# A change to a kernel

A Trainium2 kernel in raw Bass. Each change is traced through the code before it is run; then its result is given, and at the end why.

## The inputs

From the reference program:

~~~python
kernel_name = 'mk_xattn_ffn_d1_seqx_r2_3bedf5'
~~~

The reference program's inputs, by name, type and shape:

~~~text
x: float32 [4, 2048, 512]
ctx_1024: float32 [4, 154, 512]
L0_xattn_Wq: float32 [512, 1024]
L0_xattn_Wkv: float32 [512, 2048]
L0_xattn_Wout: float32 [1024, 512]
L0_xattn_bout: float32 [512]
L0_ffn_w1: float32 [2048, 512]
L0_ffn_b1: float32 [2048]
L0_ffn_w2: float32 [512, 2048]
L0_ffn_b2: float32 [512]
L0_ffn_gamma: float32 [512]
L0_ffn_beta: float32 [512]
~~~

## The kernel

This version passes the check below.

~~~python
import concourse.bass as bass
from concourse import mybir
from contextlib import ExitStack
FP32 = mybir.dt.float32
BF16 = mybir.dt.bfloat16
I16 = mybir.dt.int16
ALU = mybir.AluOpType
ACT = mybir.ActivationFunctionType
AX = mybir.AxisListType
P = 128
B, S, D = 4, 2048, 512
HID = 2048
KV = 154
INNER = 1024
T = B * S // P
KD, KH, KI = D // P, HID // P, INNER // P
HALF = HID // 2
BODY = 8
TURNS = T // BODY
TAIL = KV - P
NB = B * (TAIL + 1)
WELEMS = HID * D
EPS = 1e-5
QMAX = 127.0
OFFSET = 2 ** 14
ROUND = 1.5 * 2 ** 23
MAGIC = ROUND + OFFSET
def block_program(nc, x, ctxT, wvT, wout, bout, w1T, b1, w2T, b2, gamma, beta, out, tail_rows):
    es = ExitStack()
    with es:
        def sb(name, shape, dt=FP32):
            return es.enter_context(nc.sbuf_tensor(name, shape, dt))
        def ps(name, shape, dt=FP32):
            return es.enter_context(nc.psum_tensor(name, shape, dt))
        def sem(name):
            return es.enter_context(nc.semaphore(name))
        w1q = sb("w1q", [P, KD, HID], BF16)
        w2q = sb("w2q", [P, KH, D], BF16)
        gamma_b = sb("gamma_b", [P, D])
        beta_b = sb("beta_b", [P, D])
        b2_b = sb("b2_b", [P, D])
        bout_b = sb("bout_b", [P, D])
        b1_b = sb("b1_b", [P, HID])
        attn = sb("attn", [P, 4 * B, D])
        ident = sb("ident", [P, P], BF16)
        x1 = sb("x1", [P, 8, D])
        xb = sb("xb", [P, 8, D])
        hx = sb("hx", [P, 4, D])
        xqT = sb("xqT", [P, 2, KD, P], BF16)
        hid = sb("hid", [P, 2, HID])
        hround = sb("hround", [P, 2, HID])
        hqT = sb("hqT", [P, 2, KH, P], BF16)
        y = sb("y", [P, 4, D])
        stat6 = sb("stat6", [P, 8, 6])
        mv = sb("mv", [P, 8, 2])
        var_e = sb("var_e", [P, 8])
        rstd = sb("rstd", [P, 8])
        xmax = sb("xmax", [P, 8])
        xstep = sb("xstep", [P, 8])
        xscale = sb("xscale", [P, 8])
        xdeq = sb("xdeq", [P, 8])
        hmax = sb("hmax", [P, 8])
        hstep = sb("hstep", [P, 8])
        hscale = sb("hscale", [P, 8])
        hdeq = sb("hdeq", [P, 8])
        neg_half = sb("neg_half", [P, 1])
        flat = xb[:, 2:8, :].rearrange("p r n -> p (r n)")
        ctx = flat[:, 0:KD * B * KV].rearrange("p (k n) -> p k n", k=KD)
        ctx_tail = flat[:, KD * B * KV:KD * (B * KV + NB)]\
            .rearrange("p (k n) -> p k n", k=KD)
        raw = sb("raw", [P, 2 * KI, D])
        wv_raw, wout_raw = raw[:, 0:KI, :], raw[:, KI:2 * KI, :]
        w2_raw = raw[:, :, :].rearrange("p k n -> p (k n)")
        w1_raw = [hid, hround]
        wvo = hqT[:, :, :, :].rearrange("p a k n -> p (a k n)").bitcast(FP32)\
            .rearrange("p (k n) -> p k n", k=KD)
        tail_out = y[0:NB, 0, :]
        pick_mean = y[0:NB, 1, 0:P]
        wpart = sb("wpart", [P, 2, 16])
        wsum = sb("wsum", [P, 2])
        wmean = sb("wmean", [P, 2])
        wscale = sb("wscale", [P, 2])
        ones = sb("ones", [P, P])
        p_ffn1 = ps("p_ffn1", [P, HID])
        p_hT = ps("p_hT", [P, KH, P], BF16)
        p_xT = ps("p_xT", [P, KD, 2 * P], BF16)
        p_y = ps("p_y", [P, D])
        p_mean = p_xT[:, :, :].rearrange("p k n -> p (k n)").bitcast(FP32)
        p_wsum = p_hT[:, :, :].rearrange("p k n -> p (k n)").bitcast(FP32)
        ins_loaded = [sem(f"ins_loaded{i}") for i in range(KI)]
        ctx_loaded = sem("ctx_loaded")
        w1_loaded = [sem(f"w1_loaded{k}") for k in range(2)]
        w2_loaded = [sem(f"w2_loaded{k}") for k in range(4)]
        vec_loaded = sem("vec_loaded")
        b1_loaded = sem("b1_loaded")
        ones_set, ident_set = sem("ones_set"), sem("ident_set")
        wvo_done, wvo_copied = sem("wvo_done"), sem("wvo_copied")
        ctx_means, tail_gathered = sem("ctx_means"), sem("tail_gathered")
        attn_done, attn_copied = sem("attn_done"), sem("attn_copied")
        mean_done, mean_copied = sem("mean_done"), sem("mean_copied")
        pick_set = sem("pick_set")
        tail_stored = sem("tail_stored")
        attn_spread = [sem(f"attn_spread{b}") for b in range(B)]
        wparts_done = [sem(f"wparts_done{j}") for j in range(2)]
        wsum_done = [sem(f"wsum_done{j}") for j in range(2)]
        wtotal_done = [sem(f"wtotal_done{j}") for j in range(2)]
        wmean_done = [sem(f"wmean_done{j}") for j in range(2)]
        wscale_done = [sem(f"wscale_done{j}") for j in range(2)]
        wround_done = [sem(f"wround_done{j}") for j in range(2)]
        wclip_done = [sem(f"wclip_done{j}") for j in range(2)]
        wround_dve = [sem(f"wround_dve{j}") for j in range(2)]
        wclip_dve = [sem(f"wclip_dve{j}") for j in range(2)]
        wq_ready = [sem(f"wq_ready{j}") for j in range(2)]
        x_loaded = [sem(f"x_loaded{r}") for r in range(8)]
        x1_ready, xb_ready = sem("x1_ready"), sem("xb_ready")
        bn_done, stats_ready = sem("bn_done"), sem("stats_ready")
        var_e_done, rstd_ready = sem("var_e_done"), sem("rstd_ready")
        xstd_done, xgamma_done, xnormed = sem("xstd_done"), sem("xgamma_done"), sem("xnormed")
        xmax_done, xstep_done, xscale_ready = sem("xmax_done"), sem("xstep_done"), sem("xscale_ready")
        xdeq_ready, xround_done = sem("xdeq_ready"), sem("xround_done")
        xT_done, xqT_ready = sem("xT_done"), sem("xqT_ready")
        ffn1_done, bias_done, gelu_done = sem("ffn1_done"), sem("bias_done"), sem("gelu_done")
        hmax_done, hstep_done, hscale_ready = sem("hmax_done"), sem("hstep_done"), sem("hscale_ready")
        hdeq_ready, hround_done = sem("hdeq_ready"), sem("hround_done")
        hT_done, hqT_ready = sem("hT_done"), sem("hqT_ready")
        ffn2_done, y_ready = sem("ffn2_done"), sem("y_ready")
        y_stored = [sem(f"y_stored{r}") for r in range(4)]
        def col(t, c):
            return t[:, c % 8:c % 8 + 1]
        def live(i, c, ahead):
            return not isinstance(i, int) or 0 <= BODY * i + c + ahead < T
        def run(eng, step, before=None):
            for c in range(BODY):
                if before and c in before:
                    before[c]()
                step(0, c)
            with eng.Fori(1, TURNS - 1) as i:
                for c in range(BODY):
                    step(i, c)
            for c in range(BODY):
                step(TURNS - 1, c)
            for c in range(3):
                step(TURNS, c)
        def w_piece(j, n):
            return w1_raw[n // 2][:, n % 2, :] if j == 0 else w2_raw[:, n * HID:(n + 1) * HID]
        def wq_piece(j, n):
            return w1q[:, n, :] if j == 0 else w2q[:, 4 * n:4 * n + 4, :].rearrange("p k n -> p (k n)")
        block = es.enter_context(nc.Block())
        @block.sync
        def _(sp):
            def load_x(t):
                sp.dma_start(x1[:, t, :], x[t * P:(t + 1) * P, :]).then_inc(x_loaded[t], 16)
            for k in range(KI):
                sp.dma_start(wv_raw[:, k, :], wvT[k * P:(k + 1) * P, :]).then_inc(ins_loaded[k], 16)
            sp.dma_start(bout_b[:, :], bout.partition_broadcast(P)).then_inc(vec_loaded, 16)
            for k in range(2):
                for h in range(2):
                    sp.dma_start(w1_raw[k][:, h, :], w1T[(2 * k + h) * P:(2 * k + h + 1) * P, :])\
                        .then_inc(w1_loaded[k], 16)
            for v, t in ((gamma_b, gamma), (beta_b, beta), (b2_b, b2)):
                sp.dma_start(v[:, :], t.partition_broadcast(P)).then_inc(vec_loaded, 16)
            for t in range(6):
                load_x(t)
            def load_w2(k):
                sp.dma_start(raw[:, 4 * k:4 * k + 4, :],
                             w2T[k * 4 * P:(k + 1) * 4 * P, :].rearrange("(k p) n -> p k n", p=P))\
                    .then_inc(w2_loaded[k], 16)
            def spread_tail(b):
                mean = tail_rows[B * TAIL + b, :]
                sp.dma_start(attn[0:TAIL, 4 * b + 1, :], tail_rows[b * TAIL:(b + 1) * TAIL, :])\
                    .then_inc(attn_spread[b], 16)
                sp.dma_start(attn[TAIL:P, 4 * b + 1, :], mean.partition_broadcast(P - TAIL))\
                    .then_inc(attn_spread[b], 16)
                for r in ((2, 3) if b else (3,)):
                    sp.dma_start(attn[:, 4 * b + r, :], mean.partition_broadcast(P))\
                        .then_inc(attn_spread[b], 16)
            sp.wait_ge(wvo_done, 4)
            load_w2(0)
            load_w2(1)
            sp.wait_ge(attn_copied, 1)
            sp.dma_start(tail_rows, tail_out).then_inc(tail_stored, 16)
            load_w2(2)
            sp.wait_ge(tail_stored, 16)
            spread_tail(0)
            load_w2(3)
            load_x(6)
            load_x(7)
            sp.dma_start(b1_b[:, :], b1.partition_broadcast(P)).then_inc(b1_loaded, 16)
            for b in range(1, B):
                spread_tail(b)
            def step(i, c):
                s = BODY * i + c
                if live(i, c, 8):
                    sp.wait_ge(xb_ready, s + 1)
                    sp.dma_start(x1[:, c, :], x[bass.ds((s + 8) * P, P), :]).then_inc(x_loaded[c], 16)
                if live(i, c, -3):
                    sp.wait_ge(y_ready, s - 2)
                    sp.dma_start(out[bass.ds((s - 3) * P, P), :], y[:, (c - 3) % 4, :])\
                        .then_inc(y_stored[(c - 3) % 4], 16)
            run(sp, step)
            for r in range(4):
                sp.wait_ge(y_stored[r], 16 * (T // 4))
        @block.gpsimd
        def _(pool):
            pool.memset(ones[:, :], 1.0).then_inc(ones_set, 1)
            pool.memset(neg_half[:, :], -0.5).then_inc(ones_set, 1)
            pool.memset(ident[:, :], 0.0).then_inc(ident_set, 1)
            pool.wait_ge(ident_set, 1)
            pool.affine_select(out=ident[:, :], in_=ident[:, :], compare_op=ALU.not_equal, fill=1.0,
                               base=0, pattern=[[-1, P]], channel_multiplier=1).then_inc(ident_set, 1)
            pool.memset(pick_mean, 0.0).then_inc(pick_set, 1)
            pool.wait_ge(pick_set, 1)
            pool.affine_select(out=pick_mean, in_=pick_mean, compare_op=ALU.not_equal, fill=1.0,
                               base=-(B * TAIL), pattern=[[0, P]], channel_multiplier=1).then_inc(pick_set, 1)
            def add_attention(i, c):
                tok, r = (i, c + 2) if c + 2 < BODY else (i + 1, c + 2 - BODY)
                if isinstance(tok, int):
                    tok = tok % TURNS
                at = 2 * tok + r if r < 2 else 4 * (tok // 2) + 2
                if isinstance(tok, int):
                    a = attn[:, at, :]
                else:
                    a = attn[:, bass.ds(at, 1), :].rearrange("p a n -> p (a n)")
                pool.tensor_tensor(x1[:, c, :], x1[:, c, :], a, ALU.add).then_inc(x1_ready, 1)
            def factor(t, c):
                pool.tensor_scalar(col(var_e, c), mv[:, c % 8, 1:2], 1.0 + EPS, EPS * EPS,
                                   ALU.mult, ALU.add).then_inc(var_e_done, 1)
                pool.wait_ge(var_e_done, t + 1)
                pool.tensor_tensor(col(rstd, c), col(var_e, c), neg_half[:, :], ALU.pow)\
                    .then_inc(rstd_ready, 1)
            def affine(t, c):
                h = hx[:, c % 4, :]
                pool.wait_ge(xstd_done, t + 1)
                pool.tensor_tensor(h, h, gamma_b[:, :], ALU.mult).then_inc(xgamma_done, 1)
                pool.wait_ge(xgamma_done, t + 1)
                pool.tensor_tensor(h, h, beta_b[:, :], ALU.add).then_inc(xnormed, 1)
            def round_h(t, c):
                pool.wait_ge(xscale_ready, t + 1)
                pool.tensor_tensor(col(xdeq, c), col(xstep, c), wmean[:, 0:1], ALU.mult)\
                    .then_inc(xdeq_ready, 1)
                h = hx[:, c % 4, :]
                pool.tensor_scalar(h, h, col(xscale, c), MAGIC, ALU.mult, ALU.add)\
                    .then_inc(xround_done, 1)
            def add_b2(t, c, slot_used):
                pool.wait_ge(xstd_done, t + 1)
                if slot_used:
                    pool.wait_ge(y_ready, t - 7)
                pool.tensor_tensor(xb[:, c % 8, :], x1[:, c % 8, :], b2_b[:, :], ALU.add)\
                    .then_inc(xb_ready, 1)
            def first_sum(t):
                pool.wait_ge(x_loaded[t], 16)
                add_attention(0, t)
            def first_factor(t):
                pool.wait_ge(stats_ready, t + 1)
                factor(t, t)
            pool.wait_ge(ones_set, 2)
            pool.wait_ge(mean_copied, 1)
            first_sum(0)
            first_sum(1)
            first_factor(0)
            pool.wait_ge(vec_loaded, 64)
            affine(0, 0)
            first_factor(1)
            pool.wait_ge(wmean_done[0], 1)
            round_h(0, 0)
            affine(1, 1)
            first_sum(2)
            round_h(1, 1)
            first_sum(3)
            first_factor(2)
            affine(2, 2)
            first_sum(4)
            first_factor(3)
            add_b2(0, 0, False)
            first_sum(5)
            add_b2(1, 1, False)
            def step(i, c):
                s = BODY * i + c
                if live(i, c, 1) and live(i, c, -1):
                    round_h(s + 1, c + 1)
                n, r = i + (c + 6) // BODY, (c + 6) % BODY
                if live(i, c, -2):
                    pool.wait_ge(hstep_done, s - 1)
                    if not live(i, c, -3):
                        pool.wait_ge(wmean_done[1], 1)
                if live(i, c, 6):
                    pool.wait_ge(x_loaded[r], 16 * (n + 1))
                if live(i, c, 4):
                    pool.wait_ge(stats_ready, s + 5)
                if live(i, c, -2):
                    pool.tensor_tensor(col(hdeq, c - 2), col(hstep, c - 2), wmean[:, 1:2], ALU.mult)\
                        .then_inc(hdeq_ready, 1)
                if live(i, c, 6):
                    add_attention(n, r)
                if live(i, c, 4):
                    factor(s + 4, c + 4)
                if live(i, c, 2):
                    add_b2(s + 2, c + 2, live(i, c, -6))
                if live(i, c, 3):
                    affine(s + 3, c + 3)
            def rest_of_attention():
                pool.wait_ge(attn_copied, 1 + B)
                for b in range(B):
                    pool.wait_ge(attn_spread[b], 64 if b else 48)
            before = {0: lambda: pool.wait_ge(attn_copied, 1 + B),
                      1: rest_of_attention}
            run(pool, step, before)
        @block.scalar
        def _(act):
            for k in range(KI):
                act.dma_start(wout_raw[:, k, :], wout[k * P:(k + 1) * P, :]).then_inc(ins_loaded[k], 16)
            act.dma_start(ctx[:, :, :], ctxT.rearrange("(k p) n -> p k n", p=P)).then_inc(ctx_loaded, 16)
            for m in range(KD):
                act.wait_ge(wvo_done, m + 1)
                nc.scalar.activation(wvo[:, m, :], p_ffn1[:, m * D:(m + 1) * D], ACT.Copy)\
                    .then_inc(wvo_copied, 1)
            def round_weights(j):
                act.wait_ge(wscale_done[j], 1)
                for n in range(2):
                    w = w_piece(j, n)
                    nc.scalar.activation(w, w, ACT.Copy, scale=wscale[:, j:j + 1], bias=ROUND)\
                        .then_inc(wround_done[j], 1)
            def put_out(j, n):
                act.wait_ge(wclip_done[j], n + 1)
                nc.scalar.activation(wq_piece(j, n), w_piece(j, n), ACT.Copy, bias=-ROUND)\
                    .then_inc(wq_ready[j], 1)
            def evac_x(t, c):
                act.wait_ge(xT_done, t + 1)
                nc.scalar.activation(xqT[:, c % 2, :, :], p_xT[:, :, 0:P].bitcast(I16),
                                     ACT.Copy, bias=-float(OFFSET)).then_inc(xqT_ready, 1)
            round_weights(0)
            put_out(0, 0)
            act.wait_ge(mean_done, 1)
            nc.scalar.activation(attn[:, 2, :], p_mean, ACT.Copy).then_inc(mean_copied, 1)
            put_out(0, 1)
            for n in range(8):
                if n % 2 == 0:
                    act.wait_ge(w2_loaded[n // 2], 16)
                if n >= 1:
                    act.wait_ge(wparts_done[1], n)
                nc.scalar.activation(y[:, 2:4, :], raw[:, 2 * n:2 * n + 2, :], ACT.Abs,
                                     accum_out=wpart[:, 1, n:n + 1]).then_inc(wparts_done[1], 1)
                if n == 6:
                    evac_x(0, 0)
            round_weights(1)
            def step(i, c):
                s = BODY * i + c
                if live(i, c, -2):
                    for h in range(2):
                        act.wait_ge(hT_done, 2 * (s - 2) + h + 1)
                        if h == 0 and live(i, c, -4):
                            act.wait_ge(ffn2_done, s - 3)
                        nc.scalar.activation(hqT[:, c % 2, 8 * h:8 * h + 8, :],
                                             p_hT[:, 8 * h:8 * h + 8, :].bitcast(I16),
                                             ACT.Copy, bias=-float(OFFSET)).then_inc(hqT_ready, 1)
                if live(i, c, -1):
                    act.wait_ge(hscale_ready, s)
                    if live(i, c, -3):
                        act.wait_ge(hT_done, 2 * (s - 2))
                    nc.scalar.activation(hround[:, (c - 1) % 2, :], hid[:, (c - 1) % 2, :], ACT.Copy,
                                         scale=col(hscale, c - 1), bias=MAGIC).then_inc(hround_done, 1)
                if live(i, c, 0):
                    act.wait_ge(bias_done, 2 * s + 1)
                    g = hid[:, c % 2, 0:HALF]
                    nc.scalar.activation(g, g, ACT.Gelu).then_inc(gelu_done, 1)
                if live(i, c, 1):
                    if live(i, c, -1):
                        act.wait_ge(ffn1_done, 2 * s)
                    evac_x(s + 1, c + 1)
                if live(i, c, 0):
                    act.wait_ge(bias_done, 2 * s + 2)
                    g = hid[:, c % 2, HALF:HID]
                    nc.scalar.activation(g, g, ACT.Gelu).then_inc(gelu_done, 1)
            def finish_w2():
                for n in range(2):
                    put_out(1, n)
            run(act, step, {1: finish_w2})
        @block.vector
        def _(dve):
            dve.wait_ge(ctx_loaded, 16)
            for b in range(B):
                nc.vector.tensor_reduce(ctx_tail[:, :, B * TAIL + b], ctx[:, :, b * KV:(b + 1) * KV], AX.X, ALU.add)\
                    .then_inc(ctx_means, 1)
                nc.vector.tensor_copy(ctx_tail[:, :, b * TAIL:(b + 1) * TAIL],
                                      ctx[:, :, b * KV + P:(b + 1) * KV]).then_inc(tail_gathered, 1)
            dve.wait_ge(ctx_means, B)
            nc.vector.tensor_scalar(ctx_tail[:, :, B * TAIL:NB], ctx_tail[:, :, B * TAIL:NB],
                                    1.0 / KV, None, ALU.mult).then_inc(tail_gathered, 1)
            def mean(j, parts):
                dve.wait_ge(wparts_done[j], parts)
                nc.vector.tensor_reduce(wsum[:, j:j + 1], wpart[:, j, 0:parts], AX.X, ALU.add)\
                    .then_inc(wsum_done[j], 1)
                dve.wait_ge(wtotal_done[j], 1)
                nc.vector.tensor_scalar(wmean[:, j:j + 1], p_wsum[:, j * D:j * D + 1], 1.0 / WELEMS, EPS,
                                        ALU.mult, ALU.max).then_inc(wmean_done[j], 1)
                dve.wait_ge(wmean_done[j], 1)
                nc.vector.reciprocal(wscale[:, j:j + 1], wmean[:, j:j + 1]).then_inc(wscale_done[j], 1)
            def round_weights(j):
                dve.wait_ge(wscale_done[j], 1)
                for n in (2, 3):
                    w = w_piece(j, n)
                    nc.vector.tensor_scalar(w, w, wscale[:, j:j + 1], ROUND, ALU.mult, ALU.add)\
                        .then_inc(wround_dve[j], 1)
            def clip(j, n):
                if n < 2:
                    dve.wait_ge(wround_done[j], n + 1)
                else:
                    dve.wait_ge(wround_dve[j], n - 1)
                w = w_piece(j, n)
                nc.vector.tensor_scalar(w, w, ROUND - 1.0, ROUND + 1.0, ALU.max, ALU.min)\
                    .then_inc(wclip_done[j] if n < 2 else wclip_dve[j], 1)
            def put_out(j, n):
                dve.wait_ge(wclip_dve[j], n - 1)
                nc.vector.tensor_scalar(wq_piece(j, n), w_piece(j, n), -ROUND, None, ALU.add)\
                    .then_inc(wq_ready[j], 1)
            for k in range(2):
                dve.wait_ge(w1_loaded[k], 32)
                nc.vector.tensor_reduce(wpart[:, 0, 8 * k:8 * k + 8],
                                        w1_raw[k][:, :, :].rearrange("p h (a n) -> p (h a) n", n=D),
                                        AX.X, ALU.add, apply_absolute_value=True).then_inc(wparts_done[0], 8)
            mean(0, 16)
            round_weights(0)
            clip(0, 0)
            dve.wait_ge(vec_loaded, 16)
            dve.wait_ge(attn_done, 1)
            nc.vector.tensor_tensor(tail_out, p_y[0:NB, :], bout_b[0:NB, :], ALU.add).then_inc(attn_copied, 1)
            def attn_rows(b):
                dve.wait_ge(attn_done, b + 2)
                nc.vector.tensor_tensor(attn[:, 4 * b, :], p_ffn1[:, b * D:(b + 1) * D], bout_b[:, :], ALU.add)\
                    .then_inc(attn_copied, 1)
            def standardise(t, c):
                nc.vector.tensor_scalar(hx[:, c % 4, :], x1[:, c % 8, :],
                                        mv[:, c % 8, 0:1], col(rstd, c),
                                        ALU.subtract, ALU.mult).then_inc(xstd_done, 1)
            def h_max(t, c):
                dve.wait_ge(xnormed, t + 1)
                nc.vector.tensor_reduce(col(xmax, c), hx[:, c % 4, :], AX.X, ALU.max,
                                        apply_absolute_value=True).then_inc(xmax_done, 1)
            def h_step(t, c):
                dve.wait_ge(xmax_done, t + 1)
                nc.vector.tensor_scalar(col(xstep, c), col(xmax, c), EPS, 1.0 / QMAX,
                                        ALU.max, ALU.mult).then_inc(xstep_done, 1)
            def statistics(t, c):
                dve.wait_ge(x1_ready, t + 1)
                nc.vector.bn_stats(stat6[:, c % 8, :], x1[:, c % 8, :]).then_inc(bn_done, 1)
            def first_stats(t):
                statistics(t, t)
                dve.wait_ge(bn_done, t + 1)
                nc.vector.bn_aggr(mv[:, t, :], stat6[:, t, :]).then_inc(stats_ready, 1)
            def first_standardise(t):
                dve.wait_ge(rstd_ready, t + 1)
                standardise(t, t)
            def first_scale(t):
                h_max(t, t)
                h_step(t, t)
                dve.wait_ge(xstep_done, t + 1)
                nc.vector.reciprocal(col(xscale, t), col(xstep, t)).then_inc(xscale_ready, 1)
            clip(0, 1)
            clip(0, 2)
            attn_rows(0)
            first_stats(0)
            clip(0, 3)
            first_stats(1)
            first_standardise(0)
            put_out(0, 2)
            attn_rows(1)
            first_standardise(1)
            first_scale(0)
            put_out(0, 3)
            attn_rows(2)
            first_stats(2)
            first_scale(1)
            first_standardise(2)
            attn_rows(3)
            mean(1, 8)
            first_stats(3)
            first_stats(4)
            round_weights(1)
            dve.wait_ge(b1_loaded, 16)
            def finish_w2():
                for n in range(4):
                    clip(1, n)
                for n in (2, 3):
                    put_out(1, n)
            def bias(i, c, s, h):
                dve.wait_ge(ffn1_done, 2 * s + h + 1)
                nc.vector.scalar_tensor_tensor(hid[:, c % 2, h * HALF:(h + 1) * HALF],
                                               p_ffn1[:, h * HALF:(h + 1) * HALF], col(xdeq, c),
                                               b1_b[:, h * HALF:(h + 1) * HALF], ALU.mult, ALU.add)\
                    .then_inc(bias_done, 1)
            def step(i, c):
                s = BODY * i + c
                if live(i, c, 3):
                    dve.wait_ge(rstd_ready, s + 4)
                    if live(i, c, -1):
                        dve.wait_ge(xT_done, s)
                    standardise(s + 3, c + 3)
                if live(i, c, -3):
                    dve.wait_ge(ffn2_done, s - 2)
                    dve.wait_ge(hdeq_ready, s - 2)
                    dve.wait_ge(xb_ready, s - 2)
                    if live(i, c, -7):
                        dve.wait_ge(y_stored[(c - 3) % 4], 16 * (2 * i + (c - 3) // 4))
                    nc.vector.scalar_tensor_tensor(y[:, (c - 3) % 4, :], p_y[:, :], col(hdeq, c - 3),
                                                   xb[:, (c - 3) % 8, :], ALU.mult, ALU.add)\
                        .then_inc(y_ready, 1)
                if live(i, c, -1):
                    dve.wait_ge(gelu_done, 2 * s)
                    nc.vector.tensor_reduce(col(hmax, c - 1), hid[:, (c - 1) % 2, :], AX.X, ALU.max,
                                            apply_absolute_value=True).then_inc(hmax_done, 1)
                if live(i, c, -1):
                    dve.wait_ge(hmax_done, s)
                    nc.vector.tensor_scalar(col(hstep, c - 1), col(hmax, c - 1), EPS, 1.0 / QMAX,
                                            ALU.max, ALU.mult).then_inc(hstep_done, 1)
                    dve.wait_ge(hstep_done, s)
                    nc.vector.reciprocal(col(hscale, c - 1), col(hstep, c - 1)).then_inc(hscale_ready, 1)
                if live(i, c, 0):
                    dve.wait_ge(xdeq_ready, s + 1)
                    if live(i, c, -2):
                        dve.wait_ge(hround_done, s - 1)
                    bias(i, c, s, 0)
                if live(i, c, 2):
                    h_max(s + 2, c + 2)
                if live(i, c, 5):
                    statistics(s + 5, c + 5)
                if live(i, c, 2):
                    h_step(s + 2, c + 2)
                if live(i, c, 0):
                    bias(i, c, s, 1)
                if live(i, c, 2):
                    dve.wait_ge(xstep_done, s + 3)
                    if live(i, c, 5):
                        dve.wait_ge(bn_done, s + 6)
                    nc.vector.reciprocal(col(xscale, c + 2), col(xstep, c + 2)).then_inc(xscale_ready, 1)
                if live(i, c, 5):
                    nc.vector.bn_aggr(mv[:, (c + 5) % 8, :], stat6[:, (c + 5) % 8, :]).then_inc(stats_ready, 1)
            run(dve, step, {1: finish_w2})
        @block.tensor
        def _(pe):
            for k in range(KI):
                pe.wait_ge(ins_loaded[k], 32)
                for m in range(KD):
                    mm = nc.tensor.matmul(p_ffn1[:, m * D:(m + 1) * D], wv_raw[:, k, m * P:(m + 1) * P],
                                          wout_raw[:, k, :], start=(k == 0), stop=(k == KI - 1))
                    if k == KI - 1:
                        mm.then_inc(wvo_done, 1)
            pe.wait_ge(ones_set, 1)
            pe.wait_ge(wsum_done[0], 1)
            nc.tensor.matmul(p_wsum[:, 0:1], ones[:, :], wsum[:, 0:1], start=True, stop=True)\
                .then_inc(wtotal_done[0], 1)
            pe.wait_ge(tail_gathered, B + 1)
            for k in range(KD):
                pe.wait_ge(wvo_copied, k + 1)
                mm = nc.tensor.matmul(p_y[0:NB, :], ctx_tail[:, k, :], wvo[:, k, :],
                                      start=(k == 0), stop=(k == KD - 1))
            mm.then_inc(attn_done, 1)
            for b in range(B):
                for k in range(KD):
                    mm = nc.tensor.matmul(p_ffn1[:, b * D:(b + 1) * D], ctx[:, k, b * KV:b * KV + P],
                                          wvo[:, k, :], start=(k == 0), stop=(k == KD - 1))
                    if b == 0 and k == 1:
                        pe.wait_ge(pick_set, 2)
                        pe.wait_ge(attn_copied, 1)
                        nc.tensor.matmul(p_mean, pick_mean, tail_out, start=True, stop=True)\
                            .then_inc(mean_done, 1)
                mm.then_inc(attn_done, 1)
            pe.wait_ge(ident_set, 2)
            def transpose_h(t, c):
                pe.wait_ge(xround_done, t + 1)
                low = hx[:, c % 4, :].bitcast(BF16).rearrange("p (n two) -> p n two", two=2)[:, :, 0]
                for k in range(KD):
                    tr = nc.tensor.transpose(p_xT[:, k, 0:P], low[:, k * P:(k + 1) * P], ident[:, :])
                tr.then_inc(xT_done, 1)
            transpose_h(0, 0)
            pe.wait_ge(wsum_done[1], 1)
            nc.tensor.matmul(p_wsum[:, D:D + 1], ones[:, :], wsum[:, 1:2], start=True, stop=True)\
                .then_inc(wtotal_done[1], 1)
            def step(i, c):
                s = BODY * i + c
                if live(i, c, -2):
                    pe.wait_ge(hround_done, s - 1)
                    if not live(i, c, -3):
                        pe.wait_ge(wmean_done[1], 1)
                    else:
                        pe.wait_ge(hqT_ready, 2 * (s - 2))
                    low = hround[:, c % 2, :].bitcast(BF16).rearrange("p (n two) -> p n two", two=2)[:, :, 0]
                    for k in range(KH):
                        tr = nc.tensor.transpose(p_hT[:, k, :], low[:, k * P:(k + 1) * P], ident[:, :])
                        if k % 8 == 7:
                            tr.then_inc(hT_done, 1)
                if live(i, c, 0):
                    if not live(i, c, -1):
                        pe.wait_ge(wq_ready[0], KD)
                    pe.wait_ge(xqT_ready, s + 1)
                    for n in range(4):
                        if not live(i, c, -1):
                            pe.wait_ge(attn_copied, 2 + n)
                        if n % 2 == 0 and live(i, c, -1):
                            pe.wait_ge(bias_done, 2 * (s - 1) + n // 2 + 1)
                        for k in range(KD):
                            mm = nc.tensor.matmul(p_ffn1[:, n * D:(n + 1) * D], xqT[:, c % 2, k, :],
                                                  w1q[:, k, n * D:(n + 1) * D], start=(k == 0), stop=(k == KD - 1))
                        if n % 2 == 1:
                            mm.then_inc(ffn1_done, 1)
                if live(i, c, 1):
                    pe.wait_ge(xqT_ready, s + 1)
                    transpose_h(s + 1, c + 1)
                if live(i, c, -2):
                    if not live(i, c, -3):
                        pe.wait_ge(wq_ready[1], 4)
                    else:
                        pe.wait_ge(y_ready, s - 2)
                    for k in range(KH):
                        if k % 8 == 0:
                            pe.wait_ge(hqT_ready, 2 * (s - 2) + k // 8 + 1)
                        mm = nc.tensor.matmul(p_y[:, :], hqT[:, c % 2, k, :], w2q[:, k, :],
                                              start=(k == 0), stop=(k == KH - 1))
                    mm.then_inc(ffn2_done, 1)
            run(pe, step)
def kernel(x, ctx_1024, L0_xattn_Wq, L0_xattn_Wkv, L0_xattn_Wout, L0_xattn_bout,
           L0_ffn_w1, L0_ffn_b1, L0_ffn_w2, L0_ffn_b2, L0_ffn_gamma, L0_ffn_beta):
    import numpy as np
    import concourse.bacc as bacc
    from concourse.bass_utils import run_bass_kernel_spmd
    f = np.ascontiguousarray
    ctx = np.asarray(ctx_1024)
    arrays = {
        "x": f(np.roll(np.asarray(x).reshape(B * S, D), -2 * P, axis=0)),
        "ctxT": f(ctx.reshape(B * KV, D).T),
        "wvT": f(np.asarray(L0_xattn_Wkv)[:, INNER:].T),
        "wout": f(np.asarray(L0_xattn_Wout)),
        "bout": f(np.asarray(L0_xattn_bout)),
        "w1T": f(np.asarray(L0_ffn_w1).T),
        "b1": f(np.asarray(L0_ffn_b1)),
        "w2T": f(np.asarray(L0_ffn_w2).T),
        "b2": f(np.asarray(L0_ffn_b2)),
        "gamma": f(np.asarray(L0_ffn_gamma)),
        "beta": f(np.asarray(L0_ffn_beta)),
    }
    nc = bacc.Bacc("TRN2", target_bir_lowering=False, num_devices=1)
    args = {n: nc.dram_tensor(n, a.shape, mybir.dt.from_np(a.dtype), kind="ExternalInput").ap()
            for n, a in arrays.items()}
    out = nc.dram_tensor("out", (B * S, D), FP32, kind="ExternalOutput").ap()
    tail_rows = nc.dram_tensor("tail_rows", (NB, D), FP32, kind="Internal").ap()
    block_program(nc, out=out, tail_rows=tail_rows, **args)
    r = run_bass_kernel_spmd(nc, [arrays], core_ids=[0])
    return np.roll(np.asarray(r.results[0]["out"]), 2 * P, axis=0).reshape(B, S, D)
~~~

## The check

Each version is built for the chip and then run in the instruction-level simulator with its race detector on. The run must end, and the outputs must be finite and agree with the reference within bounds. A version can fail by a data race, a semaphore race, a deadlock, NaN or inf, wrong values, a read of memory that it has not written, or a refusal by the build. The simulator fills memory that was never written with NaN and refuses most reads of bytes that still belong to an earlier tile.

## Change 1, to the kernel above

~~~diff
--- before.py
+++ after.py
@@ -106,10 +106,8 @@
         wtotal_done = [sem(f"wtotal_done{j}") for j in range(2)]
         wmean_done = [sem(f"wmean_done{j}") for j in range(2)]
         wscale_done = [sem(f"wscale_done{j}") for j in range(2)]
-        wround_done = [sem(f"wround_done{j}") for j in range(2)]
-        wclip_done = [sem(f"wclip_done{j}") for j in range(2)]
+        wround_act = [sem(f"wround_act{j}") for j in range(2)]
         wround_dve = [sem(f"wround_dve{j}") for j in range(2)]
-        wclip_dve = [sem(f"wclip_dve{j}") for j in range(2)]
         wq_ready = [sem(f"wq_ready{j}") for j in range(2)]
         x_loaded = [sem(f"x_loaded{r}") for r in range(8)]
         x1_ready, xb_ready = sem("x1_ready"), sem("xb_ready")
@@ -129,10 +127,8 @@
             return t[:, c % 8:c % 8 + 1]
         def live(i, c, ahead):
             return not isinstance(i, int) or 0 <= BODY * i + c + ahead < T
-        def run(eng, step, before=None):
-            for c in range(BODY):
-                if before and c in before:
-                    before[c]()
+        def run(eng, step, first=0):
+            for c in range(first, BODY):
                 step(0, c)
             with eng.Fori(1, TURNS - 1) as i:
                 for c in range(BODY):
@@ -175,17 +171,15 @@
                     sp.dma_start(attn[:, 4 * b + r, :], mean.partition_broadcast(P))\
                         .then_inc(attn_spread[b], 16)
             sp.wait_ge(wvo_done, 4)
-            load_w2(0)
-            load_w2(1)
+            for k in range(4):
+                load_w2(k)
+            sp.dma_start(b1_b[:, :], b1.partition_broadcast(P)).then_inc(b1_loaded, 16)
             sp.wait_ge(attn_copied, 1)
             sp.dma_start(tail_rows, tail_out).then_inc(tail_stored, 16)
-            load_w2(2)
             sp.wait_ge(tail_stored, 16)
             spread_tail(0)
-            load_w2(3)
             load_x(6)
             load_x(7)
-            sp.dma_start(b1_b[:, :], b1.partition_broadcast(P)).then_inc(b1_loaded, 16)
             for b in range(1, B):
                 spread_tail(b)
             def step(i, c):
@@ -241,6 +235,9 @@
                 h = hx[:, c % 4, :]
                 pool.tensor_scalar(h, h, col(xscale, c), MAGIC, ALU.mult, ALU.add)\
                     .then_inc(xround_done, 1)
+            def hidden_deq(t, c):
+                pool.tensor_tensor(col(hdeq, c), col(hstep, c), wmean[:, 1:2], ALU.mult)\
+                    .then_inc(hdeq_ready, 1)
             def add_b2(t, c, slot_used):
                 pool.wait_ge(xstd_done, t + 1)
                 if slot_used:
@@ -263,48 +260,50 @@
             first_factor(1)
             pool.wait_ge(wmean_done[0], 1)
             round_h(0, 0)
-            affine(1, 1)
             first_sum(2)
             round_h(1, 1)
             first_sum(3)
             first_factor(2)
-            affine(2, 2)
             first_sum(4)
+            round_h(2, 2)
             first_factor(3)
+            first_sum(5)
+            first_factor(4)
+            round_h(3, 3)
+            pool.wait_ge(wmean_done[1], 1)
+            pool.wait_ge(hstep_done, 1)
+            hidden_deq(0, 0)
+            affine(4, 4)
+            first_sum(6)
+            first_factor(5)
             add_b2(0, 0, False)
-            first_sum(5)
             add_b2(1, 1, False)
+            pool.wait_ge(attn_copied, 1 + B)
+            for b in range(B):
+                pool.wait_ge(attn_spread[b], 64 if b else 48)
+            first_sum(7)
             def step(i, c):
                 s = BODY * i + c
-                if live(i, c, 1) and live(i, c, -1):
+                if live(i, c, 1) and live(i, c, -3):
                     round_h(s + 1, c + 1)
                 n, r = i + (c + 6) // BODY, (c + 6) % BODY
-                if live(i, c, -2):
+                if live(i, c, -3):
                     pool.wait_ge(hstep_done, s - 1)
-                    if not live(i, c, -3):
-                        pool.wait_ge(wmean_done[1], 1)
                 if live(i, c, 6):
                     pool.wait_ge(x_loaded[r], 16 * (n + 1))
                 if live(i, c, 4):
                     pool.wait_ge(stats_ready, s + 5)
-                if live(i, c, -2):
-                    pool.tensor_tensor(col(hdeq, c - 2), col(hstep, c - 2), wmean[:, 1:2], ALU.mult)\
-                        .then_inc(hdeq_ready, 1)
+                if live(i, c, -3):
+                    hidden_deq(s - 2, c - 2)
                 if live(i, c, 6):
                     add_attention(n, r)
                 if live(i, c, 4):
                     factor(s + 4, c + 4)
-                if live(i, c, 2):
-                    add_b2(s + 2, c + 2, live(i, c, -6))
+                if live(i, c, 0):
+                    add_b2(s, c, live(i, c, -8))
                 if live(i, c, 3):
                     affine(s + 3, c + 3)
-            def rest_of_attention():
-                pool.wait_ge(attn_copied, 1 + B)
-                for b in range(B):
-                    pool.wait_ge(attn_spread[b], 64 if b else 48)
-            before = {0: lambda: pool.wait_ge(attn_copied, 1 + B),
-                      1: rest_of_attention}
-            run(pool, step, before)
+            run(pool, step, 2)
         @block.scalar
         def _(act):
             for k in range(KI):
@@ -314,25 +313,18 @@
                 act.wait_ge(wvo_done, m + 1)
                 nc.scalar.activation(wvo[:, m, :], p_ffn1[:, m * D:(m + 1) * D], ACT.Copy)\
                     .then_inc(wvo_copied, 1)
-            def round_weights(j):
+            def round_weights(j, n):
                 act.wait_ge(wscale_done[j], 1)
-                for n in range(2):
-                    w = w_piece(j, n)
-                    nc.scalar.activation(w, w, ACT.Copy, scale=wscale[:, j:j + 1], bias=ROUND)\
-                        .then_inc(wround_done[j], 1)
-            def put_out(j, n):
-                act.wait_ge(wclip_done[j], n + 1)
-                nc.scalar.activation(wq_piece(j, n), w_piece(j, n), ACT.Copy, bias=-ROUND)\
-                    .then_inc(wq_ready[j], 1)
+                nc.scalar.activation(wq_piece(j, n).bitcast(I16), w_piece(j, n), ACT.Copy,
+                                     scale=wscale[:, j:j + 1]).then_inc(wround_act[j], 1)
             def evac_x(t, c):
                 act.wait_ge(xT_done, t + 1)
                 nc.scalar.activation(xqT[:, c % 2, :, :], p_xT[:, :, 0:P].bitcast(I16),
                                      ACT.Copy, bias=-float(OFFSET)).then_inc(xqT_ready, 1)
-            round_weights(0)
-            put_out(0, 0)
+            round_weights(0, 0)
+            round_weights(0, 1)
             act.wait_ge(mean_done, 1)
             nc.scalar.activation(attn[:, 2, :], p_mean, ACT.Copy).then_inc(mean_copied, 1)
-            put_out(0, 1)
             for n in range(8):
                 if n % 2 == 0:
                     act.wait_ge(w2_loaded[n // 2], 16)
@@ -342,7 +334,8 @@
                                      accum_out=wpart[:, 1, n:n + 1]).then_inc(wparts_done[1], 1)
                 if n == 6:
                     evac_x(0, 0)
-            round_weights(1)
+            round_weights(1, 0)
+            round_weights(1, 1)
             def step(i, c):
                 s = BODY * i + c
                 if live(i, c, -2):
@@ -371,10 +364,7 @@
                     act.wait_ge(bias_done, 2 * s + 2)
                     g = hid[:, c % 2, HALF:HID]
                     nc.scalar.activation(g, g, ACT.Gelu).then_inc(gelu_done, 1)
-            def finish_w2():
-                for n in range(2):
-                    put_out(1, n)
-            run(act, step, {1: finish_w2})
+            run(act, step)
         @block.vector
         def _(dve):
             dve.wait_ge(ctx_loaded, 16)
@@ -395,23 +385,16 @@
                                         ALU.mult, ALU.max).then_inc(wmean_done[j], 1)
                 dve.wait_ge(wmean_done[j], 1)
                 nc.vector.reciprocal(wscale[:, j:j + 1], wmean[:, j:j + 1]).then_inc(wscale_done[j], 1)
-            def round_weights(j):
+            def round_weights(j, n):
                 dve.wait_ge(wscale_done[j], 1)
-                for n in (2, 3):
-                    w = w_piece(j, n)
-                    nc.vector.tensor_scalar(w, w, wscale[:, j:j + 1], ROUND, ALU.mult, ALU.add)\
-                        .then_inc(wround_dve[j], 1)
+                nc.vector.tensor_scalar(wq_piece(j, n).bitcast(I16), w_piece(j, n), wscale[:, j:j + 1], None,
+                                        ALU.mult).then_inc(wround_dve[j], 1)
             def clip(j, n):
                 if n < 2:
-                    dve.wait_ge(wround_done[j], n + 1)
+                    dve.wait_ge(wround_act[j], n + 1)
                 else:
                     dve.wait_ge(wround_dve[j], n - 1)
-                w = w_piece(j, n)
-                nc.vector.tensor_scalar(w, w, ROUND - 1.0, ROUND + 1.0, ALU.max, ALU.min)\
-                    .then_inc(wclip_done[j] if n < 2 else wclip_dve[j], 1)
-            def put_out(j, n):
-                dve.wait_ge(wclip_dve[j], n - 1)
-                nc.vector.tensor_scalar(wq_piece(j, n), w_piece(j, n), -ROUND, None, ALU.add)\
+                nc.vector.tensor_scalar(wq_piece(j, n), wq_piece(j, n).bitcast(I16), -1.0, 1.0, ALU.max, ALU.min)\
                     .then_inc(wq_ready[j], 1)
             for k in range(2):
                 dve.wait_ge(w1_loaded[k], 32)
@@ -419,8 +402,9 @@
                                         w1_raw[k][:, :, :].rearrange("p h (a n) -> p (h a) n", n=D),
                                         AX.X, ALU.add, apply_absolute_value=True).then_inc(wparts_done[0], 8)
             mean(0, 16)
-            round_weights(0)
-            clip(0, 0)
+            round_weights(0, 2)
+            round_weights(0, 3)
+            clip(0, 2)
             dve.wait_ge(vec_loaded, 16)
             dve.wait_ge(attn_done, 1)
             nc.vector.tensor_tensor(tail_out, p_y[0:NB, :], bout_b[0:NB, :], ALU.add).then_inc(attn_copied, 1)
@@ -455,39 +439,67 @@
                 h_step(t, t)
                 dve.wait_ge(xstep_done, t + 1)
                 nc.vector.reciprocal(col(xscale, t), col(xstep, t)).then_inc(xscale_ready, 1)
-            clip(0, 1)
-            clip(0, 2)
-            attn_rows(0)
-            first_stats(0)
-            clip(0, 3)
-            first_stats(1)
-            first_standardise(0)
-            put_out(0, 2)
-            attn_rows(1)
-            first_standardise(1)
-            first_scale(0)
-            put_out(0, 3)
-            attn_rows(2)
-            first_stats(2)
-            first_scale(1)
-            first_standardise(2)
-            attn_rows(3)
-            mean(1, 8)
-            first_stats(3)
-            first_stats(4)
-            round_weights(1)
-            dve.wait_ge(b1_loaded, 16)
-            def finish_w2():
-                for n in range(4):
-                    clip(1, n)
-                for n in (2, 3):
-                    put_out(1, n)
-            def bias(i, c, s, h):
+            def first_affine(t):
+                h = hx[:, t, :]
+                dve.wait_ge(xstd_done, t + 1)
+                nc.vector.tensor_tensor(h, h, gamma_b[:, :], ALU.mult).then_inc(xgamma_done, 1)
+                dve.wait_ge(xgamma_done, t + 1)
+                nc.vector.tensor_tensor(h, h, beta_b[:, :], ALU.add).then_inc(xnormed, 1)
+            def bias(c, s, h):
                 dve.wait_ge(ffn1_done, 2 * s + h + 1)
                 nc.vector.scalar_tensor_tensor(hid[:, c % 2, h * HALF:(h + 1) * HALF],
                                                p_ffn1[:, h * HALF:(h + 1) * HALF], col(xdeq, c),
                                                b1_b[:, h * HALF:(h + 1) * HALF], ALU.mult, ALU.add)\
                     .then_inc(bias_done, 1)
+            def gelu_max(t, c):
+                dve.wait_ge(gelu_done, 2 * (t + 1))
+                nc.vector.tensor_reduce(col(hmax, c), hid[:, c % 2, :], AX.X, ALU.max,
+                                        apply_absolute_value=True).then_inc(hmax_done, 1)
+                dve.wait_ge(hmax_done, t + 1)
+                nc.vector.tensor_scalar(col(hstep, c), col(hmax, c), EPS, 1.0 / QMAX,
+                                        ALU.max, ALU.mult).then_inc(hstep_done, 1)
+                dve.wait_ge(hstep_done, t + 1)
+                nc.vector.reciprocal(col(hscale, c), col(hstep, c)).then_inc(hscale_ready, 1)
+            clip(0, 3)
+            clip(0, 0)
+            clip(0, 1)
+            attn_rows(0)
+            first_stats(0)
+            first_stats(1)
+            first_standardise(0)
+            attn_rows(1)
+            first_scale(0)
+            first_standardise(1)
+            first_affine(1)
+            first_scale(1)
+            attn_rows(2)
+            first_stats(2)
+            mean(1, 8)
+            attn_rows(3)
+            first_standardise(2)
+            first_affine(2)
+            dve.wait_ge(b1_loaded, 16)
+            dve.wait_ge(xdeq_ready, 1)
+            bias(0, 0, 0)
+            round_weights(1, 2)
+            bias(0, 0, 1)
+            first_scale(2)
+            round_weights(1, 3)
+            first_stats(3)
+            gelu_max(0, 0)
+            for n in (0, 1, 2, 3):
+                clip(1, n)
+            dve.wait_ge(xdeq_ready, 2)
+            bias(1, 1, 0)
+            bias(1, 1, 1)
+            first_standardise(3)
+            first_affine(3)
+            first_scale(3)
+            for t in (4, 5):
+                first_stats(t)
+            dve.wait_ge(xT_done, 1)
+            first_standardise(4)
+            first_stats(6)
             def step(i, c):
                 s = BODY * i + c
                 if live(i, c, 3):
@@ -505,20 +517,12 @@
                                                    xb[:, (c - 3) % 8, :], ALU.mult, ALU.add)\
                         .then_inc(y_ready, 1)
                 if live(i, c, -1):
-                    dve.wait_ge(gelu_done, 2 * s)
-                    nc.vector.tensor_reduce(col(hmax, c - 1), hid[:, (c - 1) % 2, :], AX.X, ALU.max,
-                                            apply_absolute_value=True).then_inc(hmax_done, 1)
-                if live(i, c, -1):
-                    dve.wait_ge(hmax_done, s)
-                    nc.vector.tensor_scalar(col(hstep, c - 1), col(hmax, c - 1), EPS, 1.0 / QMAX,
-                                            ALU.max, ALU.mult).then_inc(hstep_done, 1)
-                    dve.wait_ge(hstep_done, s)
-                    nc.vector.reciprocal(col(hscale, c - 1), col(hstep, c - 1)).then_inc(hscale_ready, 1)
+                    gelu_max(s - 1, c - 1)
                 if live(i, c, 0):
                     dve.wait_ge(xdeq_ready, s + 1)
                     if live(i, c, -2):
                         dve.wait_ge(hround_done, s - 1)
-                    bias(i, c, s, 0)
+                    bias(c, s, 0)
                 if live(i, c, 2):
                     h_max(s + 2, c + 2)
                 if live(i, c, 5):
@@ -526,7 +530,7 @@
                 if live(i, c, 2):
                     h_step(s + 2, c + 2)
                 if live(i, c, 0):
-                    bias(i, c, s, 1)
+                    bias(c, s, 1)
                 if live(i, c, 2):
                     dve.wait_ge(xstep_done, s + 3)
                     if live(i, c, 5):
@@ -534,7 +538,7 @@
                     nc.vector.reciprocal(col(xscale, c + 2), col(xstep, c + 2)).then_inc(xscale_ready, 1)
                 if live(i, c, 5):
                     nc.vector.bn_aggr(mv[:, (c + 5) % 8, :], stat6[:, (c + 5) % 8, :]).then_inc(stats_ready, 1)
-            run(dve, step, {1: finish_w2})
+            run(dve, step, 2)
         @block.tensor
         def _(pe):
             for k in range(KI):
~~~

### Trace

**1. The diff in order.**
- `wround_done`, `wclip_done` and `wclip_dve` go; `wround_act` comes.
- `run` loses `before` and gains `first`, the first unrolled trip.
- SP issues all four `load_w2` and `b1_b` before the `attn_copied` wait.
- Pool gets `hidden_deq` and a longer prologue. Its step guards change from -2 to -3, `add_b2` moves from tile s+2 to tile s, and it runs from c=2.
- ACT and DVE round weights straight into `wq_piece(...).bitcast(I16)`. `clip` is now in place on `w1q`/`w2q` and increments `wq_ready`. ACT drops `finish_w2`.
- DVE gets `first_affine` and `gelu_max`, does tiles 0 and 1 of bias in the prologue, and runs from c=2.

**2. SP loads into `raw`.** Could rows 8-15 (`wout_raw`) still be read when `load_w2(2)` and `load_w2(3)` land? `sp.wait_ge(wvo_done, 4)` needs the last increment, on the last matmul (k=7, m=3). The Trainium skill's TensorE page says matmuls complete in program order, so both operands are free.

**3. Weights.** Pieces 0 and 1 are rounded by ACT, pieces 2 and 3 by DVE. `clip(j, n)` waits on `wround_act` for n+1 or `wround_dve` for n-1. On DVE the order for j=0 is round 2, round 3, clip 2, clip 3, clip 0, clip 1, giving `wround_dve` 1 and 2 and four `wq_ready` increments. PE waits for KD=4. For j=1 there are also four clips and `wq_ready[1]` 4. The bitcast views have equal 2-byte sizes, and each in-place element is read before it is replaced. `bias(0, 0, 0)` overwrites `hid`, the raw w1 that ACT read; `clip(0, 0)` and `clip(0, 1)` earlier on DVE waited for those ACT reads. `hround` is first overwritten by ACT after `hscale_ready` 1, later than DVE's rounds of it. All operands are SBUF.

**4. DVE affine.** Does `first_affine(1)` read `gamma_b` before it has landed? DVE waits only for `vec_loaded` 16. However `first_scale(0)` precedes it and waits `xnormed` 1, which Pool's `affine(0, 0)` produces after `vec_loaded` 64, so the order is transitive. `xgamma_done` takes increments from two engines: Pool gives 1, DVE 2, 3, 4, Pool 5. Pool's fifth comes after `xstd_done` 5, issued by DVE after its own affines finished, so no foreign increment can satisfy an early wait.

**5. Prologue progress.**
- Pool's `round_h(2)` needs `xscale_ready` 3, from DVE's `first_scale(2)`, behind bias(0) and `ffn1_done` 2. PE reaches that with `wq_ready[0]` 4, `xqT_ready` 1 and `attn_copied` 5.
- DVE's `mean(1, 8)` needs ACT's eight `Abs` passes; the eighth follows `evac_x(0, 0)`, needing only `round_h(0, 0)` and PE's transpose.
- `gelu_max(0, 0)` needs both gelus and hence `evac_x(1, 1)`; Pool has already run `round_h(1, 1)`.
- `first_stats(4)` needs `first_sum(4)`, issued before Pool's `round_h(2, 2)`. `first_stats(5)` needs `first_sum(5)`, after `first_factor(3)`; DVE gave `stats_ready` 4 earlier.
- `first_standardise(4)` needs `first_factor(4)`, which needs `stats_ready` 5. `first_stats(6)` needs `first_sum(6)`, after `hstep_done` 1 and `affine(4, 4)` with `xstd_done` 5. Each is supplied earlier.

**6. Attention rows and `xb`.** `first_sum(6)` gives tok=1, r=0, at=2, covered by `mean_copied`. `first_sum(7)` gives at=3, covered by the `attn_spread` waits above it. `xb` slots 2-7 alias `ctx`; `add_b2(2)` follows `attn_copied` 5, so PE has finished with `ctx`. Later slots: at s=8, `live(i, c, -8)` holds and the wait is `y_ready` 1, tile 0 in the same slot.

**7. Middle trips.** At s=2 Pool skips `round_h(3)` and `hidden_deq(0)`, both done in the prologue. `x_loaded[0]` 32 depends on `xb_ready` 1, also in the prologue. At s=3 it runs `round_h(4)` and waits `hstep_done` 2 for `hidden_deq(1)`. At s=16 it waits `hstep_done` 15 for tile 14; DVE supplies that at its step 15. `add_b2(16)` waits `y_ready` 9, produced at DVE step 11. Nothing circular appears.

**8. Last trips on Pool.** The guard on the lower side was moved to skip tile 0. What happens at the upper side? T = 4·2048/128 = 64 and TURNS = 8. `run` ends with `for c in range(3): step(TURNS, c)`, so s = 64, 65, 66.
- s=64: `live(8, 0, -3)` is 61, true; wait `hstep_done` 63, tile 62.
- s=65: 62, true; wait 64, tile 63, the last one.
- s=66: 8·8+2-3 = 63, and 0 ≤ 63 < 64 is true. Pool issues `pool.wait_ge(hstep_done, s - 1)` with the value 65. The old guard `live(i, c, -2)` gave 64 < 64, false.

**9. Count of `hstep_done`.** Its only increment is in `gelu_max`: tile 0 in the prologue, then `gelu_max(s - 1, c - 1)` for s=2 through 64, tiles 1 through 63. At s=65, `live(8, 1, -1)` is 64, false. The total is 64, and no clear exists. The wait for 65 cannot be met, so Pool stays there and its block never ends. The other engines need only `hdeq_ready` 64, given at s=65, so the outputs may all be stored before the run stalls.

**10. Remaining places.** `p_wsum` shares banks with `p_hT`; PE still waits `wmean_done[1]` before its first hidden transpose. `xT_done` 1 guards `hx` slot 0 before `first_standardise(4)`, and step 2 waits `xT_done` 2 for slot 1. The `p_ffn1` writes of tile 0 wait `attn_copied` 2+n.

**11. Weighing.** No race or wrong value was found before the tail. The surplus Pool trip at s=66, waiting for 65 on a semaphore that ends at 64, occurs on every schedule. The forecast is a hang at the end of the kernel.

Verdict before the run: it deadlocks (chance of passing: 3 in 100).

### Result

The version deadlocked.

~~~text
DeadlockException: Deadlock detected!
simulate(): machine quiescent with 6 timeline(s) still parked — deadlock:
  The program has branches, so an instruction said to be still to come may never run.
  Core 0: PL is stuck at I-845 (TensorTensor, kernel.py:239): hstep_done (Sem177) is 64 and must be >= 65. Everything found on this core that adds to it has run; DVE I-2214 (TensorScalarPtr, kernel.py:459) is the last in program order.
  Core 0: PE is stuck at I-3886 (EventSemaphore, just after kernel.py:620): barrier_Pool_Activation_PE_DVE_SP_release (Sem97) is 0 and must be >= 1. PL I-3893 (EventSemaphore) would add 4, but comes 4 instructions after I-845, where PL is stuck.
  Core 0: ACT is stuck at I-3884 (EventSemaphore, just after kernel.py:346): barrier_Pool_Activation_PE_DVE_SP_release (Sem97) is 0 and must be >= 1. PL I-3893 (EventSemaphore) would add 4, but comes 4 instructions after I-845, where PL is stuck.
  Core 0: SP is stuck at I-3890 (EventSemaphore): barrier_Pool_Activation_PE_DVE_SP_release (Sem97) is 0 and must be >= 1. PL I-3893 (EventSemaphore) would add 4, but comes 4 instructions after I-845, where PL is stuck.
  Core 0: DVE is stuck at I-3888 (EventSemaphore, just after kernel.py:516): barrier_Pool_Activation_PE_DVE_SP_release (Sem97) is 0 and must be >= 1. PL I-3893 (EventSemaphore) would add 4, but comes 4 instructions after I-845, where PL is stuck.
~~~

## Trying a fix

Steps 8 and 9 found this fault: PL's stuck I-845, the `TensorTensor` of `hidden_deq`, is the surplus s=66 call, with `hstep_done` at 64 and 65 wanted. Both Pool guards need their old upper bound, `live(i, c, -2)`, beside the new lower one; other engines' barrier waits merely follow.

~~~diff
--- before.py
+++ after.py
@@ -288,5 +288,5 @@
                     round_h(s + 1, c + 1)
                 n, r = i + (c + 6) // BODY, (c + 6) % BODY
-                if live(i, c, -3):
+                if live(i, c, -2) and live(i, c, -3):
                     pool.wait_ge(hstep_done, s - 1)
                 if live(i, c, 6):
@@ -294,5 +294,5 @@
                 if live(i, c, 4):
                     pool.wait_ge(stats_ready, s + 5)
-                if live(i, c, -3):
+                if live(i, c, -2) and live(i, c, -3):
                     hidden_deq(s - 2, c - 2)
                 if live(i, c, 6):
~~~

The paired guards admit s=3 through 65, so `hidden_deq` covers tiles 1 through 63 after tile 0 in the prologue; `hdeq_ready` ends at 64 and s=66 emits nothing. No storage or semaphore is added. The stall came after every `hstep_done` increment, so earlier waits were met. The remaining risk is values: the new int16 weight rounding was not compared before the deadlock. A pass is likely. Chance of passing: 92 in 100.

The patched version passed the check.

The patched version passed, which confirms the cause and, for the simulated run, the int16 weight rounding that the forecast left open. It was not run on a chip. The patch cures the fault: `hidden_deq` stops at tile 63, and no order is added and no part of the change is given up. The two hunks were tested only together. The code shows no other guard that needs mending.

## Why change 1 failed

The deciding rule is arithmetic in the code: a `wait_ge` above the final count of a semaphore that nothing clears or lowers never passes. Before the change, the single guard `live(i, c, -2)` bounded the work on tile s-2 at both ends; shifting its offset to skip tile 0 moved the upper end too. A chip would hang as well: the Trainium skill's page on debugging hangs lists unsatisfiable semaphore waits as a usual cause.

The trace in hindsight. The forecast before the run was right, and by the real cause. Step 8 decided it by evaluating the new guard at s=66, and step 9 closed it by counting the increments. Step 1's "from -2 to -3" fits only the two guards of the `hidden_deq` work: the lower guard of `round_h` went from `live(i, c, -1)` to `live(i, c, -3)`, which does not touch the verdict, since `live(i, c, 1)` still bounds that work above. SP stands at the closing barrier, past its `y_stored` waits, which settles step 9's "may all be stored": the stores had completed. The progress argument of steps 5 and 7 is borne out, since every engine but Pool reached the end. The pass of the patched version also agrees with step 11, which found no race or wrong value before the tail.

To carry over. When a loop guard such as `live(i, c, k)` is shifted to drop work moved into a prologue, evaluate it at the last unrolled trips as well, and compare each wait's value there with the semaphore's total count of increments.
